# Moving the low half of the key-sum split from the Pool engine to the Vector engine, with its own semaphore, in a GroupNorm and linear-attention kernel

A Trainium2 kernel in raw Bass, reviewed for correctness before it was run.

## The reference

~~~python
import numpy as np
import jax
import jax.numpy as jnp
def _softmax(x, axis=-1):
    return jax.nn.softmax(x, axis=axis)
def _gelu(x):
    return jax.nn.gelu(x, approximate=True)
def _silu(x):
    return jax.nn.silu(x)
def _sigmoid(x):
    return jax.nn.sigmoid(x)
def _layernorm(x, axis=-1, eps=1e-5):
    m = jnp.mean(x, axis=axis, keepdims=True)
    v = jnp.var(x, axis=axis, keepdims=True)
    return (x - m) / jnp.sqrt(v + eps)
def _scatter_add(tgt, idx, src, axis=0):
    return tgt.at[idx].add(src)
def _segment_sum(src, seg, n):
    return jax.ops.segment_sum(src, seg, n)
kernel_name = 'mk_conv_preact_d1_conv_nchw512_98533f'
def setup_inputs(seed: int = 0):
    np.random.seed(seed)
    _w = jnp.asarray
    def _rec_inputs():
        import jax
        import jax.numpy as jnp
        _gk = jax.random.key(seed)
        x = -0.000125 + 0.9999 * jax.random.normal(jax.random.fold_in(_gk, 1), (16, 512, 64, 64), jnp.float32)
        return x
    x = _rec_inputs()
    def _L0_conv_setup():
        import jax, jax.numpy as jnp
        import numpy as np
        B, C, H, W = (16, 512, 64, 64)
        D = C // 8
        key = jax.random.key(seed)
        ks = jax.random.split(key, 8)
        s = 0.02
        x = jax.random.normal(ks[0], (B, C, H, W), dtype=jnp.float32)
        Wq = jax.random.normal(ks[1], (D, C), dtype=jnp.float32) * s
        bq = jnp.zeros((D,), dtype=jnp.float32)
        Wk = jax.random.normal(ks[2], (D, C), dtype=jnp.float32) * s
        bk = jnp.zeros((D,), dtype=jnp.float32)
        Wv = jax.random.normal(ks[3], (C, C), dtype=jnp.float32) * s
        bv = jnp.zeros((C,), dtype=jnp.float32)
        gamma = jnp.full((1,), 0.5, dtype=jnp.float32)
        return {'x': x, 'Wq': Wq, 'bq': bq, 'Wk': Wk, 'bk': bk, 'Wv': Wv, 'bv': bv, 'gamma': gamma}
    _L0_conv_all = _L0_conv_setup()
    _L0_conv_in = {k: v for k, v in _L0_conv_all.items() if k in ('Wq', 'bq', 'Wk', 'bk', 'Wv', 'bv', 'gamma', )}
    del _L0_conv_all
    return {
        "x": x,
        "L0_conv_Wq": _L0_conv_in["Wq"],
        "L0_conv_bq": _L0_conv_in["bq"],
        "L0_conv_Wk": _L0_conv_in["Wk"],
        "L0_conv_bk": _L0_conv_in["bk"],
        "L0_conv_Wv": _L0_conv_in["Wv"],
        "L0_conv_bv": _L0_conv_in["bv"],
        "L0_conv_gamma": _L0_conv_in["gamma"],
    }
def reference(x, L0_conv_Wq, L0_conv_bq, L0_conv_Wk, L0_conv_bk, L0_conv_Wv, L0_conv_bv, L0_conv_gamma):
    import jax
    import jax.numpy as jnp
    def _L0_conv_ref(x, Wq, bq, Wk, bk, Wv, bv, gamma):
        import jax, jax.numpy as jnp
        import numpy as np
        B, C, H, W = (16, 512, 64, 64)
        D = C // 8
        b, c, h, w = x.shape
        n = h * w
        xf = x.reshape(b, c, n)
        q = jnp.einsum('bcn,dc->bdn', xf, Wq) + bq[None, :, None]
        k = jnp.einsum('bcn,dc->bdn', xf, Wk) + bk[None, :, None]
        v = jnp.einsum('bcn,oc->bon', xf, Wv) + bv[None, :, None]
        vk = jnp.einsum('bcn,bdn->bcd', v, k)
        out = jnp.einsum('bcd,bdn->bcn', vk, q)
        out = out.reshape(b, c, h, w)
        return gamma * out + x
    def _gn(v, G=32, eps=1e-5):
        B_, C_, H_, W_ = v.shape
        g = v.reshape(B_, G, C_ // G, H_, W_)
        m = jnp.mean(g, axis=(2, 3, 4), keepdims=True)
        s = jnp.var(g, axis=(2, 3, 4), keepdims=True)
        return ((g - m) / jnp.sqrt(s + eps)).reshape(v.shape)
    def _ln_c(v, eps=1e-6):
        m = jnp.mean(v, axis=1, keepdims=True)
        s = jnp.var(v, axis=1, keepdims=True)
        return (v - m) / jnp.sqrt(s + eps)
    def _ln_t(v, eps=1e-5):
        m = jnp.mean(v, axis=-1, keepdims=True)
        s = jnp.var(v, axis=-1, keepdims=True)
        return (v - m) / jnp.sqrt(s + eps)
    def _to_tokens(v):
        B_, C_, H_, W_ = v.shape
        return v.reshape(B_, C_, H_ * W_).transpose(0, 2, 1)
    def _from_tokens(t, like):
        B_, C_, H_, W_ = like.shape
        return t.transpose(0, 2, 1).reshape(B_, C_, H_, W_)
    x = x + _L0_conv_ref(_gn(x), L0_conv_Wq, L0_conv_bq, L0_conv_Wk, L0_conv_bk, L0_conv_Wv, L0_conv_bv, L0_conv_gamma)
    return x
_drawn_inputs = setup_inputs
def setup_inputs(seed=0):
    import zlib
    import numpy as np
    out = dict(_drawn_inputs(seed))
    spreads = {'L0_conv_bq': (0.0, 0.1), 'L0_conv_bk': (0.0, 0.1), 'L0_conv_bv': (0.0, 0.1)}
    factors = {}
    for name, (base, spread) in spreads.items():
        noise = np.random.default_rng([zlib.crc32(name.encode()), seed]).standard_normal(out[name].shape)
        drawn = base * np.exp(spread * noise) if base else spread * noise
        out[name] = jnp.asarray(drawn.astype(out[name].dtype))
    for name, factor in factors.items():
        out[name] = (out[name] * factor).astype(out[name].dtype)
    return out
~~~

## The kernel before

This version failed with a data race:

~~~text
RaceCondition: Serialization hazard (Pool instruction with Q7 core 4 reading SBUF partitions 64-79 then Pool instruction with Q7 core 0 reading SBUF partitions 64-79): the earlier instruction is Pool instruction #49 and engine Pool is only synchronized with Pool instructions through #42 when the current instruction issues; two Q7 cores both reading, or both writing, the same 16 SBUF partitions at the same time can corrupt data and hang the Pool engine (seen on trn2 hardware). Make the Pool engine wait for the earlier instruction's completion before it issues the current one.
Earlier instruction:
I-721 :  PL TensorScalarPtr out=[dt.float32@ksum_beta_set+384:[[512, 128], [1, 128]]] in=[dt.float32@ksum_all_set:[[128, 128], [1, 128]], dt.float32@beta0_set+3:[[4, 128], [1, 1]], 1] op0=AluOpType.mult reverse0=False op1=AluOpType.mult reverse1=False apply_transpose=False is_tensor_scalar_addr=False is_scalar_tensor_tensor=False is_tensor_tensor_scan=False negate_second_output=False  update:S[s_kb]++1
Current instruction:
I-722 :  PL TensorTensor out=[dt.float32r@ksum_hl_set+8192:[[128, 64], [1, 128]]] in=[dt.float32@ksum_all_set+8192:[[128, 64], [1, 128]], dt.float32@ksum_hl_set+8192:[[128, 64], [1, 128]]] op=AluOpType.subtract  update:S[s_kb]++1
~~~

~~~python
import concourse.bass as bass
from concourse import mybir
from contextlib import ExitStack
def bass_groupnorm_linear_attention(
    nc: bass.Bass,
    x: bass.AP,
    Wq: bass.AP,
    bq: bass.AP,
    Wk: bass.AP,
    bk: bass.AP,
    Wv: bass.AP,
    bv: bass.AP,
    gamma: bass.AP,
    out: bass.AP,
):
    f32, f32r = mybir.dt.float32, mybir.dt.float32r
    ALU = mybir.AluOpType
    ACT = mybir.ActivationFunctionType
    P = 128
    IMAGES, C, HEIGHT, WIDTH = x.shape
    N = HEIGHT * WIDTH
    D = Wq.shape[0]
    CC = C // P
    TN = 512
    TILES = N // TN
    CHUNKS = TN // P
    STEPS = TILES * CHUNKS
    GROUP = C // 32
    EPS = 1e-5
    Q_OWN = 4
    LAG = CHUNKS
    assert 2 * D == P and CC == CHUNKS and IMAGES % 2 == 0
    STEP_SUM = LAG // 2
    STEP_J = STEP_SUM + 1
    STEP_VK = STEP_SUM + 2
    STEP_OUT = STEP_SUM + 3
    UNITS = TILES * CC
    PART = 2
    PARTS = UNITS // PART
    LOAD_LAG = 2
    UNITS_AT = [0] * STEPS
    left = UNITS
    for s in range(STEP_OUT, STEPS):
        UNITS_AT[s] = min(2, left)
        left -= UNITS_AT[s]
    UNITS_BEFORE = [sum(UNITS_AT[:s]) for s in range(STEPS + 1)]
    PROJECT_AT = [[] for _ in range(STEPS)]
    for n in range(UNITS):
        PROJECT_AT[max(n // 2, n - 2)].append((n // CC, n % CC))
    TILE_OUT_AT = {}
    for s in range(STEPS):
        for t, c in PROJECT_AT[s]:
            if c == CC - 1:
                TILE_OUT_AT[s + 1] = t
    SUM_AT = [[2 * s - LAG, 2 * s - LAG + 1] if s < LAG // 2 else [s - LAG] if s >= LAG else []
              for s in range(STEPS)]
    STEP_STATS = STEP_OUT + 5
    STEP_SCALE = STEPS - 4
    WV_AT = {c + 1: c for c in range(CC)}
    STEP_KSUM = 2 * CHUNKS
    KSUM_TILES = sum(s <= STEP_KSUM for s in TILE_OUT_AT)
    STAT_PRODUCTS = 4
    STATS_AT = [[] for _ in range(STEPS)]
    for n in range(TILES * CC):
        STATS_AT[STEP_STATS + n * (STEP_SCALE - STEP_STATS) // UNITS].append((n // CC, n % CC))
    first_left = STEP_SCALE - CC
    RESIDUAL_AT = [[s - CC] if CC <= s < STEP_SCALE else [] for s in range(STEPS)]
    for n in range(first_left, UNITS):
        RESIDUAL_AT[(n - first_left) // 2].append(n - UNITS)
    BY_DVE, BY_POOL = range(2)
    POOL_TOO = [3 * CHUNKS, 4 * CHUNKS]
    LOW_BY = [BY_POOL if s % 2 or s in POOL_TOO else BY_DVE for s in range(STEPS)]
    RING_SMALL = 2
    RING = RING_SMALL + UNITS
    x_v = x.rearrange("b (c p) h w -> b p c (h w)", p=P)
    out_v = out.rearrange("b (c p) h w -> b p c (h w)", p=P)
    ctx = ExitStack()
    with ctx:
        def sb(name, shape, dt=f32):
            return ctx.enter_context(nc.sbuf_tensor(name, shape, dt))
        def pb(name, shape, dt=f32):
            return ctx.enter_context(nc.psum_tensor(name, shape, dt))
        def sem(name):
            return ctx.enter_context(nc.semaphore(name))
        X = [sb(f"X{i}", [P, CC, N]) for i in range(2)]
        q_own = [sb(f"q_own{i}", [P, Q_OWN, TN], f32r) for i in range(2)]
        q_shared = sb("q_shared", [P, TILES - Q_OWN, TN], f32r)
        xT_hi = sb("xT_hi", [P, CHUNKS, C], f32r)
        xT_lo = sb("xT_lo", [P, CHUNKS, C], f32r)
        xT_whole = sb("xT_whole", [P, C])
        kT_hl = [sb(f"kT_hl{i}", [P, CHUNKS, P], f32r) for i in range(2)]
        k_row = sb("k_row", [P, TN])
        k_nat = k_row[D:P, :]
        W_raw = sb("W_raw", [P, CC, P])
        W_fold = [sb(f"W_fold{i}", [P, CC, P]) for i in range(2)]
        WvT = sb("WvT", [P, CC, C])
        ST = sb("ST", [P, C])
        ksum_beta = sb("ksum_beta", [P, CC, P])
        SC = ST[:, :].rearrange("p (c j) -> p c j", j=P)
        VK_hi = sb("VK_hi", [P, C], f32r)
        VK_lo = sb("VK_lo", [P, C], f32r)
        identity = sb("identity", [P, P])
        fold_halves = sb("fold_halves", [P, P])
        group_mean = sb("group_mean", [P, P])
        all_n = sb("all_n", [P, P])
        bn = sb("bn", [P, CC, TILES, 6])
        mv = sb("mv", [P, CC, 2])
        dev = sb("dev", [P, CC])
        e2 = sb("e2", [P, CC])
        gvar = sb("gvar", [P, CC])
        dev2 = sb("dev2", [P, CC])
        minus_half = sb("minus_half", [P, CC])
        beta_mean = sb("beta_mean", [P, CC, 2])
        b_raw = sb("b_raw", [P, 1])
        gamma_col = sb("gamma_col", [P, 1])
        kmean = sb("kmean", [P, 1])
        ksum_rows = sb("ksum_rows", [P, P])
        neg_mean = [sb(f"neg_mean{i}", [P, CC]) for i in range(2)]
        scale_a = [sb(f"scale_a{i}", [P, CC]) for i in range(2)]
        scale_a1 = [sb(f"scale_a1{i}", [P, CC]) for i in range(2)]
        beta = [sb(f"beta{i}", [P, CC]) for i in range(2)]
        b_fold = [sb(f"b_fold{i}", [P, 1]) for i in range(2)]
        ksum_all = sb("ksum_all", [P, P])
        ksum_hl = sb("ksum_hl", [P, P], f32r)
        bv_hl = sb("bv_hl", [P, C], f32r)
        bv_all = xT_whole[:, :]
        bv_rows = sb("bv_rows", [P, 2])
        Wv_nat = X[1][:, 0, 0:CC * C].rearrange("p (o c) -> p o c", c=C)
        W_nat = X[1][:, 1, 0:C]
        ps_qk = [pb(f"ps_qk{i}", [P, TN]) for i in range(2)]
        ps_xT = [pb(f"ps_xT{i}", [P, C]) for i in range(2)]
        ps_kT = pb("ps_kT", [P, TN])
        ps_S = pb("ps_S", [P, C])
        ps_ring = [pb(f"ps_ring{i}", [P, TN]) for i in range(2)]
        s_weights = sem("s_weights")
        s_wv = sem("s_wv")
        s_bv = sem("s_bv")
        s_x = [[sem(f"s_x{i}_{r}") for r in range(PARTS)] for i in range(2)]
        s_y = [sem(f"s_y{r}") for r in range(PARTS)]
        s_const0 = sem("s_const0")
        s_const = sem("s_const")
        s_wt = sem("s_wt")
        s_wc = sem("s_wc")
        s_bn = sem("s_bn")
        s_mean = sem("s_mean")
        s_stat = sem("s_stat")
        s_sprod = sem("s_sprod")
        s_taken = sem("s_taken")
        s_fold = sem("s_fold")
        s_proj = sem("s_proj")
        s_xT = sem("s_xT")
        s_kT = sem("s_kT")
        s_S = sem("s_S")
        s_k = sem("s_k")
        s_qhi = sem("s_qhi")
        s_qlo = sem("s_qlo")
        s_kThi = sem("s_kThi")
        s_kTlo = sem("s_kTlo")
        s_xThi = sem("s_xThi")
        s_xTwhole = sem("s_xTwhole")
        s_xTlo = [sem("s_xTlo_dve"), sem("s_xTlo_pool")]
        s_sum = sem("s_sum")
        s_ring = sem("s_ring")
        s_free = sem("s_free")
        s_res = sem("s_res")
        s_kb = sem("s_kb")
        s_passed = sem("s_passed")
        block = ctx.enter_context(nc.Block())
        def tile_no(p, t):
            return p * TILES + t
        def step_no(p, s):
            return p * STEPS + s
        def settle(eng):
            eng.sem_inc(s_passed, 1)
        def q_tile(parity, t):
            return q_own[parity][:, t, :] if t < Q_OWN else q_shared[:, t - Q_OWN, :]
        def low_no(p, s):
            return p * LOW_BY.count(LOW_BY[s]) + LOW_BY[:s].count(LOW_BY[s])
        def is_int(v):
            return isinstance(v, int)
        def ring_small(p, k):
            return (p - 1) * RING + k
        def ring_out(p, u):
            return ring_small(p, RING_SMALL + u)
        def out_banks(tail):
            return ps_ring + ps_qk if tail else ps_ring
        def ring_read(number):
            return number + 3
        WEIGHT_LOADS = 6
        STAT = 5
        KB = CC + 1
        SMALL = 2
        def periods(eng, period):
            period(0, 0)
            with eng.Fori(0, IMAGES // 2 - 1) as it:
                period(it * 2 + 1, 1)
                period(it * 2 + 2, 0)
            period(IMAGES - 1, 1)
            period(IMAGES, 0)
        def wait_count(eng, s, value):
            if not is_int(value) or value > 0:
                eng.wait_ge(s, value)
        @block.sync
        def _(sp):
            sp.dma_start(W_nat[0:D, :], Wq).then_inc(s_weights, 16)
            sp.dma_start(W_nat[D:P, :], Wk).then_inc(s_weights, 16)
            with nc.allow_non_contiguous_dma(reason="one bias per partition"):
                sp.dma_start(b_raw[0:D, :], bq.rearrange("(p a) -> p a", a=1)).then_inc(s_weights, 16)
                sp.dma_start(b_raw[D:P, :], bk.rearrange("(p a) -> p a", a=1)).then_inc(s_weights, 16)
                sp.dma_start(gamma_col[:, :], gamma.rearrange("(a n) -> a n", a=1).to_broadcast([P, 1]))\
                    .then_inc(s_weights, 16)
            sp.dma_start(bv_all, bv.rearrange("(a n) -> a n", a=1).to_broadcast([P, C])).then_inc(s_weights, 16)
            def part(array, r):
                t, c = r * PART // CC, r * PART % CC
                return array[:, c:c + PART, t * TN:(t + 1) * TN]
            def load(p, buffer, r):
                sp.dma_start(part(X[buffer], r), part(x_v[p], r)).then_inc(s_x[buffer][r], 16)
            for r in range(PARTS):
                load(0, 0, r)
            sp.dma_start(Wv_nat, Wv.rearrange("(o p) c -> p o c", p=P)).then_inc(s_wv, 16)
            sp.wait_ge(s_wc, CC + 1)
            for r in range(PARTS):
                load(1, 1, r)
            def period(p, parity):
                if is_int(p) and p == 0:
                    return
                other = 1 - parity
                loads = not (is_int(p) and p >= IMAGES - 1)
                for r in range(PARTS + LOAD_LAG):
                    if r < PARTS:
                        sp.wait_ge(s_free, ring_read(ring_out(p, (r + 1) * PART - 1)))
                        sp.dma_start(part(out_v[p - 1], r), part(X[other], r)).then_inc(s_y[r], 16)
                    if loads and r >= LOAD_LAG:
                        sp.wait_ge(s_y[r - LOAD_LAG], p * 16)
                        load(p + 1, other, r - LOAD_LAG)
            periods(sp, period)
            for r in range(PARTS):
                sp.wait_ge(s_y[r], IMAGES * 16)
        @block.gpsimd
        def _(pool):
            nc.gpsimd.memset(identity[:, :], 0.0).then_inc(s_const0, 1)
            nc.gpsimd.memset(group_mean[:, :], 1.0 / GROUP).then_inc(s_const0, 1)
            nc.gpsimd.memset(all_n[:, :], float(N)).then_inc(s_const0, 1)
            nc.gpsimd.memset(minus_half[:, :], -0.5).then_inc(s_const0, 1)
            pool.wait_ge(s_const0, 4)
            nc.gpsimd.affine_select(out=identity[:, :], in_=identity[:, :], compare_op=ALU.not_equal, fill=1.0,
                                    base=0, pattern=[[-1, P]], channel_multiplier=1).then_inc(s_const, 1)
            gm = group_mean[:, :].rearrange("p (g c) -> p g c", c=GROUP)
            nc.gpsimd.affine_select(out=gm, in_=gm, compare_op=ALU.is_ge, fill=0.0, base=0,
                                    pattern=[[-GROUP, P // GROUP], [0, GROUP]], channel_multiplier=1)\
                .then_inc(s_const0, 1)
            pool.wait_ge(s_const0, 5)
            nc.gpsimd.affine_select(out=gm, in_=gm, compare_op=ALU.is_ge, fill=0.0, base=GROUP - 1,
                                    pattern=[[GROUP, P // GROUP], [0, GROUP]], channel_multiplier=-1)\
                .then_inc(s_const, 1)
            def chain(ins, value):
                ins.then_inc(s_stat, 1)
                pool.wait_ge(s_stat, value)
                settle(pool)
            def deviations(p, parity):
                pool.wait_ge(s_taken, p * STAT + 1)
                chain(nc.gpsimd.tensor_tensor(dev[:, :], mv[:, :, 0], neg_mean[parity][:, :], ALU.add), p * STAT + 1)
                chain(nc.gpsimd.tensor_tensor(dev2[:, :], dev[:, :], dev[:, :], ALU.mult), p * STAT + 2)
                nc.gpsimd.tensor_tensor(e2[:, :], dev2[:, :], mv[:, :, 1], ALU.add).then_inc(s_stat, 1)
            def scales(p, parity):
                a = scale_a[parity][:, :]
                pool.wait_ge(s_taken, p * STAT + 2)
                chain(nc.gpsimd.tensor_tensor(a, gvar[:, :], minus_half[:, :], ALU.pow), p * STAT + 4)
                for c in range(CC):
                    nc.gpsimd.tensor_scalar(W_fold[parity][:, c, :], W_raw[:, c, :], scale_a[parity][:, c:c + 1],
                                            1.0, ALU.mult, ALU.mult).then_inc(s_fold, 1)
                nc.gpsimd.tensor_tensor(beta[parity][:, :], a, neg_mean[parity][:, :], ALU.mult)
                nc.gpsimd.tensor_tensor(beta_mean[:, :, 0], a, neg_mean[parity][:, :], ALU.mult)
                nc.gpsimd.tensor_tensor(beta_mean[:, :, 1], a, dev[:, :], ALU.mult)
                chain(nc.gpsimd.tensor_scalar(scale_a1[parity][:, :], a, 1.0, 1.0, ALU.mult, ALU.add),
                      p * STAT + 5)
            def residual(p, parity, t, c):
                if c == 0:
                    pool.wait_ge(s_proj, tile_no(p, t) + 1)
                    pool.wait_ge(s_xT, step_no(p, (t + 1) * CHUNKS))
                    settle(pool)
                xs = X[parity][:, c, t * TN:(t + 1) * TN]
                nc.gpsimd.tensor_scalar(xs, xs, scale_a1[parity][:, c:c + 1], beta[parity][:, c:c + 1],
                                        ALU.mult, ALU.add).then_inc(s_res, 1)
            def ksum_products(p, parity):
                pool.wait_ge(s_taken, p * STAT + 5)
                if not (is_int(p) and p == 0):
                    pool.wait_ge(s_free, ring_read(ring_small(p, 0)))
                settle(pool)
                for c in range(CC):
                    nc.gpsimd.tensor_scalar(ksum_beta[:, c, :], ksum_all[:, :], beta[parity][:, c:c + 1],
                                            1.0, ALU.mult, ALU.mult).then_inc(s_kb, 1)
                nc.gpsimd.tensor_tensor(ksum_hl[D:P, :], ksum_all[D:P, :], ksum_hl[D:P, :].bitcast(f32),
                                        ALU.subtract).then_inc(s_kb, 1)
            def xT_low(p, s):
                pool.wait_ge(s_xTwhole, low_no(p, s) + 1)
                j = s % CHUNKS
                nc.gpsimd.tensor_tensor(xT_lo[:, j, :], xT_whole[:, :], xT_hi[:, j, :].bitcast(f32),
                                        ALU.subtract).then_inc(s_xTlo[BY_POOL], 1)
            def period(p, parity):
                if is_int(p) and p == IMAGES:
                    for n in [n for at in RESIDUAL_AT for n in at if n < 0]:
                        residual(p - 1, 1 - parity, TILES + n // CC, n % CC)
                    return
                for s in range(STEPS):
                    if not (is_int(p) and p == IMAGES - 1):
                        if s == STEP_SCALE + 1:
                            deviations(p + 1, 1 - parity)
                        if s == STEP_SCALE + 2:
                            scales(p + 1, 1 - parity)
                    if s == STEP_KSUM + 4:
                        ksum_products(p, parity)
                    for n in RESIDUAL_AT[s]:
                        if n >= 0:
                            residual(p, parity, n // CC, n % CC)
                        elif not (is_int(p) and p == 0):
                            residual(p - 1, 1 - parity, TILES + n // CC, n % CC)
                    if LOW_BY[s] == BY_POOL:
                        xT_low(p, s)
            pool.wait_ge(s_weights, WEIGHT_LOADS * 16)
            for k in range(2):
                row = k * D // 2
                nc.gpsimd.tensor_tensor(bv_rows[:, k:k + 1], identity[:, row:row + 1],
                                        identity[:, D + row:D + row + 1], ALU.add)
            bv_halves = [[xT_hi[:, k, :], xT_lo[:, k, :]] for k in range(2)]
            nc.gpsimd.tensor_scalar(bv_halves[0][0], bv_all, 1.0, 1.0, ALU.mult, ALU.mult).then_inc(s_bv, 1)
            pool.wait_ge(s_bv, 1)
            nc.gpsimd.tensor_tensor(bv_halves[0][1], bv_all, bv_halves[0][0].bitcast(f32), ALU.subtract)\
                .then_inc(s_bv, 1)
            pool.wait_ge(s_bv, 2)
            for k in range(2):
                nc.gpsimd.tensor_scalar(bv_halves[1][k], bv_halves[0][k].bitcast(f32), bv_rows[:, k:k + 1], 1.0,
                                        ALU.mult, ALU.mult).then_inc(s_bv, 1)
            pool.wait_ge(s_bv, 4)
            nc.gpsimd.tensor_tensor(bv_hl[:, :], bv_halves[1][0].bitcast(f32), bv_halves[1][1].bitcast(f32),
                                    ALU.add).then_inc(s_bv, 1)
            pool.wait_ge(s_wc, 1)
            deviations(0, 0)
            scales(0, 0)
            periods(pool, period)
        @block.scalar
        def _(act):
            act.wait_ge(s_bv, 5)
            act.wait_ge(s_weights, WEIGHT_LOADS * 16)
            def k_out(p, parity, t):
                n = tile_no(p, t)
                if t == 0:
                    act.wait_ge(s_taken, p * STAT + 3)
                act.wait_ge(s_proj, n + 1)
                wait_count(act, s_kT, n)
                nc.scalar.activation(k_nat, ps_qk[t % 2][D:P, :], ACT.Identity, bias=b_fold[parity][D:P, :]).then_inc(s_k, 1)
            def q_high(p, parity, t):
                if t >= Q_OWN and not (is_int(p) and p == 0):
                    act.wait_ge(s_ring, ring_out(p, (t + 1) * CC))
                nc.scalar.activation(q_tile(parity, t)[0:D, :], ps_qk[t % 2][0:D, :], ACT.Identity,
                                     bias=b_fold[parity][0:D, :]).then_inc(s_qhi, 1)
            def kT_high(p, t):
                n = tile_no(p, t)
                act.wait_ge(s_kT, n + 1)
                wait_count(act, s_S, (n - 1) * CHUNKS)
                nc.scalar.activation(kT_hl[t % 2][:, :, 0:D], ps_kT[:, 0:CHUNKS * D].rearrange("p (j d) -> p j d", d=D),
                                     ACT.Copy).then_inc(s_kThi, 1)
            def xT_high(p, s):
                g = step_no(p, s)
                act.wait_ge(s_xT, g + 1)
                wait_count(act, s_S, g - LAG + 1)
                nc.scalar.activation(xT_hi[:, s % CHUNKS, :], ps_xT[s % 2][:, :], ACT.Copy).then_inc(s_xThi, 1)
            def xT_for_pool(p, s):
                if LOW_BY[s] == BY_POOL:
                    wait_count(act, s_xTlo[BY_POOL], low_no(p, s))
                    nc.scalar.activation(xT_whole[:, :], ps_xT[s % 2][:, :], ACT.Copy).then_inc(s_xTwhole, 1)
            def statistics_taken(p, parity, k):
                act.wait_ge(s_sprod, p * STAT_PRODUCTS + k + 1)
                if k == 0:
                    nc.scalar.activation(neg_mean[parity][:, :], ps_ring[0][:, 0:CC], ACT.Copy, scale=-1.0)\
                        .then_inc(s_taken, 1)
                if k == 1:
                    nc.scalar.activation(gvar[:, :], ps_ring[1][:, 0:CC], ACT.Copy, bias=EPS).then_inc(s_taken, 1)
                if k == 2:
                    nc.scalar.activation(b_fold[parity][:, :], ps_ring[0][:, 0:1], ACT.Identity, bias=b_raw[:, :])
                    nc.scalar.activation(kmean[:, :], ps_ring[0][:, 1:2], ACT.Identity, bias=b_raw[:, :])\
                        .then_inc(s_taken, 1)
                    act.wait_ge(s_taken, p * STAT + 3)
                    nc.scalar.activation(ksum_rows[:, :], fold_halves[:, :], ACT.Copy, scale=kmean[:, :])\
                        .then_inc(s_taken, 1)
                if k == 3:
                    wait_count(act, s_kb, p * KB)
                    nc.scalar.activation(ksum_all[:, :], ps_kT[:, 0:P], ACT.Copy)
                    nc.scalar.activation(ksum_hl[:, :], ps_kT[:, 0:P], ACT.Copy).then_inc(s_taken, 1)
            def period(p, parity):
                tail = is_int(p) and p == IMAGES
                last = is_int(p) and p == IMAGES - 1
                for s in range(0 if tail else STEPS):
                    if s + 1 in TILE_OUT_AT:
                        k_out(p, parity, TILE_OUT_AT[s + 1])
                    if s == STEP_SCALE + 1 and not last:
                        statistics_taken(p + 1, 1 - parity, 0)
                    if s in TILE_OUT_AT:
                        kT_high(p, TILE_OUT_AT[s])
                    xT_high(p, s)
                    if s + 1 in TILE_OUT_AT:
                        q_high(p, parity, TILE_OUT_AT[s + 1])
                    if s == STEP_SCALE + 2 and not last:
                        statistics_taken(p + 1, 1 - parity, 1)
                    xT_for_pool(p, s)
                    if s == 0:
                        statistics_taken(p, parity, 2)
                    if s == STEP_KSUM:
                        statistics_taken(p, parity, 3)
            for k in range(2):
                statistics_taken(0, 0, k)
            periods(act, period)
        @block.tensor
        def _(pe):
            pe.wait_ge(s_const, 2)
            pe.wait_ge(s_weights, WEIGHT_LOADS * 16)
            for c in range(CC):
                last = nc.tensor.transpose(ps_xT[0][:, c * P:(c + 1) * P], W_nat[:, c * P:(c + 1) * P],
                                           identity[:, :])
            last.then_inc(s_wt, 1)
            def transpose_wv(c):
                if c == 0:
                    pe.wait_ge(s_wv, 16)
                    pe.wait_ge(s_taken, 3)
                if c >= 2:
                    pe.wait_ge(s_wc, c)
                for o in range(CC):
                    last = nc.tensor.transpose(ps_ring[c % 2][:, o * P:(o + 1) * P],
                                               Wv_nat[:, o, c * P:(c + 1) * P], identity[:, :])
                last.then_inc(s_wt, 1)
            def project(p, parity, t, c):
                if c == 0:
                    n = tile_no(p, t)
                    wait_count(pe, s_k, n - 1)
                    wait_count(pe, s_qlo, n - 1)
                if t == 0:
                    pe.wait_ge(s_fold, p * CC + c + 1)
                mm = nc.tensor.matmul(ps_qk[t % 2][:, :], W_fold[parity][:, c, :],
                                      X[parity][:, c, t * TN:(t + 1) * TN], start=(c == 0), stop=(c == CC - 1))
                if c == CC - 1:
                    mm.then_inc(s_proj, 1)
            def transpose_x(p, parity, s):
                if s >= 2 or not (is_int(p) and p == 0):
                    before = (p, s - 2) if s >= 2 else (p - 1, STEPS + s - 2)
                    pe.wait_ge(s_xTwhole if LOW_BY[before[1]] == BY_POOL else s_xTlo[BY_DVE], low_no(*before) + 1)
                for c in range(CC):
                    last = nc.tensor.transpose(ps_xT[s % 2][:, c * P:(c + 1) * P],
                                               X[parity][:, c, s * P:(s + 1) * P], identity[:, :])
                last.then_inc(s_xT, 1)
            def transpose_k(p, t):
                n = tile_no(p, t)
                pe.wait_ge(s_k, n + 1)
                wait_count(pe, s_kTlo, n)
                if t == KSUM_TILES:
                    pe.wait_ge(s_taken, p * STAT + 5)
                settle(pe)
                for j in range(CHUNKS):
                    last = nc.tensor.transpose(ps_kT[:, j * D:(j + 1) * D], k_nat[:, j * P:(j + 1) * P],
                                               identity[D:P, D:P])
                last.then_inc(s_kT, 1)
            def x_kT(p, s):
                t, j = s // CHUNKS, s % CHUNKS
                if j == 0:
                    pe.wait_ge(s_kTlo, tile_no(p, t) + 1)
                if s == 0:
                    wait_count(pe, s_sum, (p - 1) * SMALL + 1)
                pe.wait_ge(s_xTlo[LOW_BY[s]], low_no(p, s) + 1)
                nc.tensor.matmul(ps_S[:, :], kT_hl[t % 2][:, j, :], xT_hi[:, j, :], start=(s == 0), stop=False)
                nc.tensor.matmul(ps_S[:, :], kT_hl[t % 2][:, j, :], xT_lo[:, j, :], start=False,
                                 stop=(s == STEPS - 1)).then_inc(s_S, 1)
            def product_j(p):
                number = ring_small(p, 0)
                pe.wait_ge(s_free, ring_read(number - 2))
                pe.wait_ge(s_sum, (p - 1) * SMALL + 1)
                for c in range(CC):
                    last = nc.tensor.matmul(ps_ring[0][:, c * P:(c + 1) * P], ST[:, c * P:(c + 1) * P],
                                            fold_halves[:, :], start=True, stop=True)
                last.then_inc(s_ring, 1)
            def product_vk(p, other):
                number = ring_small(p, 1)
                pe.wait_ge(s_free, ring_read(number - 2))
                pe.wait_ge(s_kb, p * KB)
                nc.tensor.matmul(ps_ring[1][:, :], ksum_hl[:, :], bv_hl[:, :], start=True, stop=False)
                pe.wait_ge(s_free, ring_read(ring_small(p, 0)))
                for c in range(CC):
                    last = nc.tensor.matmul(ps_ring[1][:, :], SC[:, c, :], WvT[:, c, :], start=False,
                                            stop=(c == CC - 1))
                last.then_inc(s_ring, 1)
            def sums(p, s, first, tail):
                for step in SUM_AT[s]:
                    if step < 0 and not first:
                        x_kT(p - 1, STEPS + step)
                    if step >= 0 and not tail:
                        x_kT(p, step)
            def output_unit(p, other, u):
                t, c = u // CC, u % CC
                number = ring_out(p, u)
                if u == 0:
                    pe.wait_ge(s_qlo, p * TILES)
                    pe.wait_ge(s_sum, p * SMALL)
                banks = out_banks(is_int(p) and p == IMAGES)
                if u < 2 or u >= len(banks):
                    pe.wait_ge(s_free, ring_read(number - (2 if u < 2 else len(banks))))
                q = q_tile(other, t)
                bank = banks[u % len(banks)]
                nc.tensor.matmul(bank[:, :], VK_hi[:, c * P:(c + 1) * P], q, start=True, stop=False)
                if u == 0:
                    pe.wait_ge(s_free, ring_read(ring_small(p, 1)))
                nc.tensor.matmul(bank[:, :], VK_lo[:, c * P:(c + 1) * P], q, start=False, stop=True)\
                    .then_inc(s_ring, 1)
            def statistics_product(p, k):
                bank = ps_ring[k % 2] if k < 3 else ps_kT
                if k == 0:
                    if is_int(p) and p == 1:
                        pe.wait_ge(s_wc, CC + 1)
                    if not (is_int(p) and p <= 1):
                        pe.wait_ge(s_free, ring_read(ring_small(p, 0) - 1))
                    pe.wait_ge(s_mean, p + 1)
                    last = nc.tensor.matmul(bank[:, 0:CC], group_mean[:, :], mv[:, :, 0], start=True, stop=True)
                if k == 1:
                    pe.wait_ge(s_stat, p * STAT + 3)
                    last = nc.tensor.matmul(bank[:, 0:CC], group_mean[:, :], e2[:, :], start=True, stop=True)
                if k == 2:
                    pe.wait_ge(s_stat, p * STAT + 5)
                    for c in range(CC):
                        last = nc.tensor.matmul(bank[:, 0:2], W_raw[:, c, :], beta_mean[:, c, :],
                                                start=(c == 0), stop=(c == CC - 1))
                if k == 3:
                    wait_count(pe, s_kTlo, tile_no(p, KSUM_TILES))
                    pe.wait_ge(s_taken, p * STAT + 4)
                    last = nc.tensor.matmul(bank[:, 0:P], all_n[D:P, :], ksum_rows[D:P, :], start=True, stop=True)
                last.then_inc(s_sprod, 1)
            def period(p, parity):
                tail = is_int(p) and p == IMAGES
                first = is_int(p) and p == 0
                last = is_int(p) and p == IMAGES - 1
                other = 1 - parity
                for s in range(STEPS):
                    if s == 0:
                        sums(p, s, first, tail)
                        if not tail:
                            transpose_x(p, parity, s)
                    if not tail:
                        for tile, chunk in PROJECT_AT[s]:
                            project(p, parity, tile, chunk)
                        if s == STEP_SCALE + 1 and not last:
                            statistics_product(p + 1, 0)
                        if s > 0:
                            transpose_x(p, parity, s)
                        if s == STEP_SCALE + 2 and not last:
                            statistics_product(p + 1, 1)
                    if s == STEP_J and not first:
                        if not tail:
                            pe.wait_ge(s_taken, p * STAT + 3)
                            settle(pe)
                        product_j(p)
                    if s == STEP_VK and not first:
                        product_vk(p, other)
                    if not first:
                        for u in range(UNITS_BEFORE[s], UNITS_BEFORE[s + 1])[:1]:
                            output_unit(p, other, u)
                    if not tail and s in TILE_OUT_AT:
                        transpose_k(p, TILE_OUT_AT[s])
                    if s > 0:
                        sums(p, s, first, tail)
                    if not first:
                        for u in range(UNITS_BEFORE[s], UNITS_BEFORE[s + 1])[1:]:
                            output_unit(p, other, u)
                    if not tail and s == 0:
                        statistics_product(p, 2)
                    if first and s in WV_AT:
                        transpose_wv(WV_AT[s])
                    if not tail and s == STEP_KSUM:
                        statistics_product(p, 3)
            for k in range(2):
                statistics_product(0, k)
            periods(pe, period)
        @block.vector
        def _(dve):
            dve.wait_ge(s_const, 2)
            for h in range(2):
                nc.vector.tensor_tensor(fold_halves[:, h * D:(h + 1) * D], identity[:, 0:D], identity[:, D:P],
                                        ALU.add).then_inc(s_free, 1)
            dve.wait_ge(s_wt, 1)
            nc.vector.tensor_copy(W_raw[:, :, :].rearrange("p c j -> p (c j)"), ps_xT[0][:, :]).then_inc(s_wc, 1)
            def tile_stats(p, buffer, t, c):
                if c % PART == 0:
                    dve.wait_ge(s_x[buffer][(t * CC + c) // PART], (p - buffer + 2) * 8)
                nc.vector.bn_stats(bn[:, c, t, :], X[buffer][:, c, t * TN:(t + 1) * TN]).then_inc(s_bn, 1)
            def taken(number, k):
                dve.wait_ge(s_ring, number + 1)
                return ps_ring[k % 2]
            def means(p):
                dve.wait_ge(s_bn, (p + 1) * TILES * CC)
                settle(dve)
                for c in range(CC):
                    last = nc.vector.bn_aggr(mv[:, c, :], bn[:, c, :, :].rearrange("p t k -> p (t k)"))
                last.then_inc(s_mean, 1)
            def q_low(p, parity, t):
                q = q_tile(parity, t)
                dve.wait_ge(s_qhi, tile_no(p, t) + 1)
                nc.vector.scalar_tensor_tensor(out=q[D:P, :], in0=ps_qk[t % 2][0:D, :],
                                               scalar=b_fold[parity][0:D, :],
                                               in1=q[0:D, :].bitcast(f32),
                                               op0=ALU.add, op1=ALU.subtract).then_inc(s_qlo, 1)
            def kT_low(p, t):
                dve.wait_ge(s_kThi, tile_no(p, t) + 1)
                nc.vector.tensor_tensor(kT_hl[t % 2][:, :, D:P],
                                        ps_kT[:, 0:CHUNKS * D].rearrange("p (j d) -> p j d", d=D),
                                        kT_hl[t % 2][:, :, 0:D].bitcast(f32), ALU.subtract).then_inc(s_kTlo, 1)
            def xT_low(p, s):
                j = s % CHUNKS
                dve.wait_ge(s_xThi, step_no(p, s) + 1)
                nc.vector.tensor_tensor(xT_lo[:, j, :], ps_xT[s % 2][:, :], xT_hi[:, j, :].bitcast(f32),
                                        ALU.subtract).then_inc(s_xTlo[BY_DVE], 1)
            def gather_sum(p):
                dve.wait_ge(s_S, p * STEPS)
                nc.vector.tensor_copy(ST[:, :], ps_S[:, :]).then_inc(s_sum, 1)
            def normalise_sum(p, other):
                bank = taken(ring_small(p, 0), 0)
                dve.wait_ge(s_kb, p * KB)
                for c in range(CC):
                    last = nc.vector.scalar_tensor_tensor(out=SC[:, c, :], in0=bank[:, c * P:(c + 1) * P],
                                                          scalar=scale_a[other][:, c:c + 1],
                                                          in1=ksum_beta[:, c, :], op0=ALU.mult, op1=ALU.add)
                last.then_inc(s_free, 1)
            def split_vk(p):
                bank = taken(ring_small(p, 1), 1)
                nc.vector.tensor_scalar(VK_hi[:, :], bank[:, :], gamma_col[:, :], None, ALU.mult)\
                    .then_inc(s_sum, 1)
                dve.wait_ge(s_sum, p * SMALL)
                nc.vector.scalar_tensor_tensor(out=VK_lo[:, :], in0=bank[:, :], scalar=gamma_col[:, :],
                                               in1=VK_hi[:, :].bitcast(f32), op0=ALU.mult, op1=ALU.subtract)\
                    .then_inc(s_free, 1)
            def result(p, other, u):
                t, c = u // CC, u % CC
                dve.wait_ge(s_ring, ring_out(p, u) + 1)
                banks = out_banks(is_int(p) and p == IMAGES)
                bank = banks[u % len(banks)]
                dve.wait_ge(s_res, ((p - 1) * TILES + t) * CC + c + 1)
                y = X[other][:, c, t * TN:(t + 1) * TN]
                nc.vector.tensor_tensor(y, bank[:, :], y, ALU.add).then_inc(s_free, 1)
            def period(p, parity):
                tail = is_int(p) and p == IMAGES
                first = is_int(p) and p == 0
                last = is_int(p) and p == IMAGES - 1
                other = 1 - parity
                for s in range(STEPS):
                    if s == STEP_SUM and not first:
                        gather_sum(p)
                    if s in TILE_OUT_AT and not tail:
                        q_low(p, parity, TILE_OUT_AT[s])
                        kT_low(p, TILE_OUT_AT[s])
                    if not first:
                        if s == STEP_J:
                            normalise_sum(p, other)
                        if s == STEP_VK:
                            split_vk(p)
                        for u in range(UNITS_BEFORE[s], UNITS_BEFORE[s + 1]):
                            result(p, other, u)
                    if not tail:
                        if LOW_BY[s] == BY_DVE:
                            xT_low(p, s)
                        if not last:
                            if first and s in WV_AT:
                                c = WV_AT[s]
                                dve.wait_ge(s_wt, c + 2)
                                nc.vector.tensor_copy(WvT[:, c, :], ps_ring[c % 2][:, :]).then_inc(s_wc, 1)
                            for tile, chunk in STATS_AT[s]:
                                tile_stats(p + 1, other, tile, chunk)
                            if s == STEP_SCALE - 1:
                                means(p + 1)
            dve.wait_ge(s_weights, WEIGHT_LOADS * 16)
            for t in range(TILES):
                for c in range(CC):
                    tile_stats(0, 0, t, c)
            means(0)
            periods(dve, period)
_INS = ['x', 'L0_conv_Wq', 'L0_conv_bq', 'L0_conv_Wk', 'L0_conv_bk', 'L0_conv_Wv', 'L0_conv_bv', 'L0_conv_gamma']
def kernel(**inputs):
    import numpy as _np
    import concourse.bacc as _bacc
    from concourse import mybir as _mybir
    from concourse.bass_utils import run_bass_kernel_spmd as _run
    nc = _bacc.Bacc("TRN2", target_bir_lowering=False, num_devices=1)
    arrays, args = {}, []
    for name in _INS:
        a = _np.ascontiguousarray(inputs[name])
        arrays[f"in_{name}_dram"] = a
        args.append(nc.dram_tensor(f"in_{name}_dram", a.shape, _mybir.dt.from_np(a.dtype), kind="ExternalInput").ap())
    shape, dtype = inputs['x'].shape, _mybir.dt.from_np(_np.dtype('float32'))
    args.append(nc.dram_tensor("out_0_dram", shape, dtype, kind="ExternalOutput").ap())
    bass_groupnorm_linear_attention(nc, *args)
    r = _run(nc, [arrays], core_ids=[0])
    return r.results[0]["out_0_dram"]
~~~

## The change

The key sum is kept as a float32r high half on partitions 0 to 63 of `ksum_hl` and a rounding remainder on partitions 64 to 127. The Vector engine now forms that remainder at step `STEP_KSUM + 1`, so every Pool instruction covers all 128 partitions from partition 0. A new semaphore `s_klow` counts the remainders, and `s_kb` now counts only the four `ksum_beta` products per image. The ScalarE, TensorE and VectorE waits are rewritten to match the two counts.

~~~diff
--- before.py
+++ after.py
@@ -162,8 +162,9 @@
         s_sum = sem("s_sum")
         s_ring = sem("s_ring")
         s_free = sem("s_free")
         s_res = sem("s_res")
+        s_klow = sem("s_klow")
         s_kb = sem("s_kb")
         s_passed = sem("s_passed")
         block = ctx.enter_context(nc.Block())
         def tile_no(p, t):
@@ -187,9 +188,8 @@
         def ring_read(number):
             return number + 3
         WEIGHT_LOADS = 6
         STAT = 5
-        KB = CC + 1
         SMALL = 2
         def periods(eng, period):
             period(0, 0)
             with eng.Fori(0, IMAGES // 2 - 1) as it:
@@ -281,18 +281,16 @@
                     settle(pool)
                 xs = X[parity][:, c, t * TN:(t + 1) * TN]
                 nc.gpsimd.tensor_scalar(xs, xs, scale_a1[parity][:, c:c + 1], beta[parity][:, c:c + 1],
                                         ALU.mult, ALU.add).then_inc(s_res, 1)
-            def ksum_products(p, parity):
+            def ksum_times_beta(p, parity):
                 pool.wait_ge(s_taken, p * STAT + 5)
                 if not (is_int(p) and p == 0):
                     pool.wait_ge(s_free, ring_read(ring_small(p, 0)))
                 settle(pool)
                 for c in range(CC):
                     nc.gpsimd.tensor_scalar(ksum_beta[:, c, :], ksum_all[:, :], beta[parity][:, c:c + 1],
                                             1.0, ALU.mult, ALU.mult).then_inc(s_kb, 1)
-                nc.gpsimd.tensor_tensor(ksum_hl[D:P, :], ksum_all[D:P, :], ksum_hl[D:P, :].bitcast(f32),
-                                        ALU.subtract).then_inc(s_kb, 1)
             def xT_low(p, s):
                 pool.wait_ge(s_xTwhole, low_no(p, s) + 1)
                 j = s % CHUNKS
                 nc.gpsimd.tensor_tensor(xT_lo[:, j, :], xT_whole[:, :], xT_hi[:, j, :].bitcast(f32),
@@ -308,9 +306,9 @@
                             deviations(p + 1, 1 - parity)
                         if s == STEP_SCALE + 2:
                             scales(p + 1, 1 - parity)
                     if s == STEP_KSUM + 4:
-                        ksum_products(p, parity)
+                        ksum_times_beta(p, parity)
                     for n in RESIDUAL_AT[s]:
                         if n >= 0:
                             residual(p, parity, n // CC, n % CC)
                         elif not (is_int(p) and p == 0):
@@ -383,9 +381,10 @@
                     act.wait_ge(s_taken, p * STAT + 3)
                     nc.scalar.activation(ksum_rows[:, :], fold_halves[:, :], ACT.Copy, scale=kmean[:, :])\
                         .then_inc(s_taken, 1)
                 if k == 3:
-                    wait_count(act, s_kb, p * KB)
+                    wait_count(act, s_kb, p * CC)
+                    wait_count(act, s_klow, p)
                     nc.scalar.activation(ksum_all[:, :], ps_kT[:, 0:P], ACT.Copy)
                     nc.scalar.activation(ksum_hl[:, :], ps_kT[:, 0:P], ACT.Copy).then_inc(s_taken, 1)
             def period(p, parity):
                 tail = is_int(p) and p == IMAGES
@@ -478,9 +477,9 @@
                 last.then_inc(s_ring, 1)
             def product_vk(p, other):
                 number = ring_small(p, 1)
                 pe.wait_ge(s_free, ring_read(number - 2))
-                pe.wait_ge(s_kb, p * KB)
+                pe.wait_ge(s_klow, p)
                 nc.tensor.matmul(ps_ring[1][:, :], ksum_hl[:, :], bv_hl[:, :], start=True, stop=False)
                 pe.wait_ge(s_free, ring_read(ring_small(p, 0)))
                 for c in range(CC):
                     last = nc.tensor.matmul(ps_ring[1][:, :], SC[:, c, :], WvT[:, c, :], start=False,
@@ -617,9 +616,9 @@
                 dve.wait_ge(s_S, p * STEPS)
                 nc.vector.tensor_copy(ST[:, :], ps_S[:, :]).then_inc(s_sum, 1)
             def normalise_sum(p, other):
                 bank = taken(ring_small(p, 0), 0)
-                dve.wait_ge(s_kb, p * KB)
+                dve.wait_ge(s_kb, p * CC)
                 for c in range(CC):
                     last = nc.vector.scalar_tensor_tensor(out=SC[:, c, :], in0=bank[:, c * P:(c + 1) * P],
                                                           scalar=scale_a[other][:, c:c + 1],
                                                           in1=ksum_beta[:, c, :], op0=ALU.mult, op1=ALU.add)
@@ -660,8 +659,12 @@
                             result(p, other, u)
                     if not tail:
                         if LOW_BY[s] == BY_DVE:
                             xT_low(p, s)
+                        if s == STEP_KSUM + 1:
+                            dve.wait_ge(s_taken, p * STAT + 5)
+                            nc.vector.tensor_tensor(ksum_hl[D:P, :], ksum_all[D:P, :], ksum_hl[D:P, :].bitcast(f32),
+                                                    ALU.subtract).then_inc(s_klow, 1)
                         if not last:
                             if first and s in WV_AT:
                                 c = WV_AT[s]
                                 dve.wait_ge(s_wt, c + 2)
~~~

## The check

The check is the build for the chip, then a run in the instruction-level simulator with its race detector on. The run must end, and the outputs must be finite and agree with the reference within bounds. The ways it can end:

A. it passes
B. a data race: two accesses to the same memory (SBUF, PSUM or DRAM) that nothing orders, a PSUM bank conflict among them
C. a semaphore race: a wait that different increments can meet, or an increment or clear that is not ordered with a wait and can change what the wait sees
D. deadlock or hang: instructions wait on each other for ever, whether the build finds the cycle, the simulator stops, or the run times out
E. NaN or inf turns up in an output or on the way
F. wrong values: finite, but they differ from the reference by more than the check allows
G. a read of memory that was never written or still holds another tile's data, or an access out of bounds
H. the build refuses the kernel: no space, an operand or instruction that the hardware rules do not allow, or a check of the builder such as low-precision accumulation
I. the chip stops the program with an error

## The review, before the run

The sizes are STEPS = 32, TILES = 8, CC = 4, STEP_KSUM = 8 and KSUM_TILES = 2. `LOW_BY` gives Pool 18 steps and DVE 14.

**Old hazard.** The only Pool instruction that started off partition 0 was the `ksum_hl[D:P, :]` subtract, and it is gone. The memsets, affine_selects, `bv_*` setup, `deviations`, `scales`, `residual`, `ksum_times_beta` and `xT_low` all span 128 partitions from 0. No two Q7 cores therefore meet on one block of 16 partitions.

**`ksum_all` and `ksum_hl`.**
- Write to DVE read: ScalarE writes both, and the second write raises `s_taken`. Per image `s_taken` gains 1, 1, 2 and 1, so `dve.wait_ge(s_taken, p * STAT + 5)` is met exactly after k == 3. Pool's `ksum_all` read relied on this same order, and the detector let it through before the old failure.
- DVE to PE: the remainder raises `s_klow` to p + 1 in period p. `pe.wait_ge(s_klow, p)` in `product_vk` therefore covers image p − 1. In the tail p = 16, and periods 0 to 15 give 16 increments.
- Overwrite: before k == 3, ScalarE waits `s_kb >= p * CC`, `s_klow >= p` and `s_sprod`. The last comes from PE at step 8, after `product_vk` read `ksum_hl` at step 4. At p = 0 the two zero counts are skipped, and nothing earlier reads the tensors.

**`ksum_beta`.** There are four increments per image. `normalise_sum` waits `p * CC` for image p − 1, and Pool's next write waits on `s_free` of `ring_small(p, 0)`. No wait using `KB` remains.

**Deadlock.** This is the place deserving least trust, because DVE now blocks at step 9.
- It needs ScalarE step 8, which needs `statistics_product(p, 3)` at the end of PE step 8.
- That PE point needs tile 1's `kT_low` (DVE step 6), `x_kT(p, 4)` (DVE step 4), and unit 7, whose bank is freed by unit 5 at DVE step 7.
- The new wait comes after DVE has consumed units 8 and 9 of step 9. PE can therefore go on, and `transpose_k(2)` at step 10 needs the same `s_taken`.
- `tile_stats` starts at step 10, and part r's reload depends only on results through unit 2r + 5. There is no cycle.

**New instruction.** Both SBUF inputs and the output start at partition 64, the same quadrant, so the Vector rule on inputs from different quadrants is not touched. The in-place access is elementwise. The float32r output and the bitcast match `kT_low`. No memory is added, only one semaphore.

**Code past the old stopping point.**
- Ring: 34 entries per period, with two initial increments giving `number + 3`. The bank reuse distances are 2, and 4 in the tail. The tail's ps_qk banks are covered by `s_qlo >= p * TILES`.
- `ps_S`: the first matmul waits for `gather_sum`. `ps_kT`: tile 2's transpose waits for k == 3 to be read.
- `ps_xT`: reuse waits on the last reader, `s_xTwhole` or DVE's `s_xTlo`.
- `q_shared`: `q_high` waits on `s_ring` through that tile's last unit. `q_own` alternates by parity.
- X: residual waits for projection and transposes, result for `s_res`, store for `s_free`, and reload for `s_y`. The load counts `(p - buffer + 2) * 8` are right.
- Same-engine reads after writes have waits: `VK_hi`, `kmean`, `bn` and the `chain` calls.

**Numerics.** Every row of `ksum_all` equals N·kmean. `bv_hl` holds bv high on rows 0 and 64 and bv low on rows 32 and 96, so the four cross products sum to ksum·bv. Moving the subtract does not alter the arithmetic. The key, query and VK splits recombine through the duplicated halves.

The remaining doubt is that the last run stopped in the first image, so the loop and tail are checked only by reading.

A 0.80, B 0.09, C 0.02, D 0.03, E 0.01, F 0.03, G 0.01, H 0.01, I 0.00

Forecast: A

## The result

The version passed the check.

## Why

**Pool.** The earlier run decides this place. Its report sets one Pool instruction's core 4 against the next one's core 0, both reading partitions 64-79. The current instruction there is the subtract at `ksum_hl_set+8192`. With 128 elements per row that offset is partition 64, so the message counts cores from the instruction's start partition. That subtract was the only Pool instruction not starting at partition 0. It now runs on the Vector engine, and the remaining Pool instructions all cover `[:, ...]`, so core k always meets the same 16 partitions.

**`ksum_all` and `ksum_hl`.** ScalarE writes both in k == 3, and the second write raises `s_taken`. Each image adds 1 + 1 + 2 + 1 = 5, so `dve.wait_ge(s_taken, p * STAT + 5)` is met only after both writes. The subtract reads and overwrites rows 64 to 127 element by element. Both inputs and the output start at partition 64, so the VectorE page's rule about two SBUF inputs in different quadrants is not met.

**The reader.** `pe.wait_ge(s_klow, p)` stands before the matmul that takes `ksum_hl` for image p − 1. Without that remainder, rows 64 to 127 still hold the high half. `bv_hl` is nonzero at rows 0, 32, 64 and 96, so the ksum·bv term would come out at about twice its right value (not run).

**Overwriting.** ScalarE waits `s_kb` for `p * CC` and `s_klow` for `p`. Its `s_sprod` wait also places it after PE step 8, beyond `product_vk` at step 4. The two counts are therefore probably redundant; a build without them was not run.

**Counts.** Pool now adds four to `s_kb` per image, and every wait uses `p * CC`. Suppose `normalise_sum` had kept a factor of 5. In period 1 that Vector wait stands at step 3 and needs 5, with only 4 given in period 0. Pool's next increments stand at step 12, behind a wait on `s_free` that `normalise_sum` itself raises. Each would wait for the other (not run).

**Last image.** The new block sits under `if not tail:` but outside `if not last:`. Periods 0 to 15 give 16 increments, and the tail waits for 16. Nested under `if not last:`, it would give 15 and PE would wait for ever (not run).

**Position in the Vector stream.** The block is at step 9, after the results of units 8 and 9. It needs ScalarE step 8, which needs the end of PE step 8, where unit 7 needs the bank freed by unit 5 at Vector step 7. At the end of step 6 the same wait would have closed a cycle: the Vector engine would stand there before the result of unit 4 at its step 7. PE's unit 6, at its step 8, needs that result before it can form the product behind `s_taken` (not run).

**What is not settled.** The pass shows the whole program ran without a report and within bounds. It gives no error margin, and it does not show which waits are necessary.

## On a chip

No chip run is shown, so float32r rounding and real engine timing are known only as the simulator models them. The SBUF page says a Vector instruction with two SBUF inputs contends with a GpSimd instruction that reads SBUF; the moved subtract is such an instruction, which by that page should cost time and not order.

## The review in hindsight

The review forecast A, and A came. The deciding step was its check that the subtract on `ksum_hl[D:P, :]` was "The only Pool instruction that started off partition 0", made by listing every Pool instruction and not just the reported pair. That closed the known fault and any sibling of it.

The second useful step was recounting the split semaphores: four increments of `s_kb` per image against `p * CC`, and 16 of `s_klow` against the tail's wait at p = 16. The third was placing the new Vector wait in step order against ScalarE step 8 and PE step 8, through the unit whose bank had to be free.

Its remaining doubt, code past the earlier stopping point, was fair: that run had stopped at the subtract and could say nothing of what followed. No real flaw appears. The deadlock argument could have added how much slack the position has: read the same way, the end of step 7 closes no cycle and the end of step 6 does (neither was run).

## What to carry to other kernels

When a GpSimd instruction covers a partition range that does not start at 0, check it against its unsynchronised Pool neighbours: the tool message here shows core 0 at work on partition 64. When an instruction moves to another engine, split its semaphore count, recount every wait on the old one, and check that the last trip still gives its increment. Then place the new wait in step order and follow what its producer needs back to the waiting engine.
